# A change to a kernel

A Trainium2 kernel in Tile. Each change is traced through the code before it is run; then its result is given, and at the end why.

## The inputs

From the reference program:

~~~python
kernel_name = 'mk_seq_postln_d2_jaxref_r4_9bc4da'
~~~

The reference program's inputs, by name, type and shape:

~~~text
L0_attn_data: float32 [4, 1024, 1024]
L0_attn_weight: float32 [1024, 1024]
L0_attn_mask: int32 [1024, 1024]
L0_ffn_weight: float32 [1024, 1024]
L0_ffn_bias: float32 [1024]
L0_ffn_lora_A: float32 [3, 16, 1024]
L0_ffn_lora_B: float32 [3, 1024, 16]
L0_ffn_lora_start_indices: int32 [4]
L1_attn_Win: float32 [128, 1024]
L1_attn_bin: float32 [128]
L1_attn_ln1_w: float32 [4, 128]
L1_attn_ln1_b: float32 [4, 128]
L1_attn_phz_re: float32 [4, 128]
L1_attn_phz_im: float32 [4, 128]
L1_attn_lc_re: float32 [4, 128]
L1_attn_lc_im: float32 [4, 128]
L1_attn_sc_lin: float32 [4, 128]
L1_attn_ln2_w: float32 [4, 128]
L1_attn_ln2_b: float32 [4, 128]
L1_attn_W1: float32 [4, 512, 128]
L1_attn_b1: float32 [4, 512]
L1_attn_W2: float32 [4, 128, 512]
L1_attn_b2: float32 [4, 128]
L1_attn_lnl_w: float32 [128]
L1_attn_lnl_b: float32 [128]
L1_attn_Wout: float32 [1024, 128]
L1_attn_bout: float32 [1024]
L1_ffn_W: float32 [1024, 1024]
L1_ffn_b: float32 [1024]
L1_ffn_A: float32 [8, 16, 1024]
L1_ffn_B: float32 [8, 1024, 16]
L1_ffn_router_W: float32 [8, 1024]
L1_ffn_router_b: float32 [8]
~~~

## The kernel

This version passes the check below.

~~~python
from contextlib import ExitStack
from functools import partial
import concourse.bass as bass
import concourse.tile as tile
from concourse import mybir
from concourse._compat import with_exitstack
from concourse.bass import ds
from concourse.masks import make_identity
F32 = mybir.dt.float32
I32 = mybir.dt.int32
AF = mybir.ActivationFunctionType
ALU = mybir.AluOpType
AX = mybir.AxisListType
PSUM = bass.MemoryType.PSUM
P = 128
NB = 4
S = 1024
D = 1024
NT = NB * S // P
TB = S // P
KC = D // P
HF = 512
BLK = 32
N_LORA, R0 = 3, 16
N_EXP, R1 = 8, 16
LORA_SCALE0 = 1.0
LORA_SCALE1 = 2.0
Q_START, Q_STOP = 179, S - 1
DEPTH, DIM, DFF = 4, 128, 512
FC = DFF // P
EPS = 1e-5
U = 512
NU = NB * S // U
HU = U // 2
LAYER = 13
_NAMES = ["ln1_w", "ln1_b", "phz_re", "phz_im", "lc_re", "lc_im", "sc_lin", "ln2_w", "ln2_b", "b2"]
COL = {n: i * DEPTH for i, n in enumerate(_NAMES)}
COL["b1"] = len(_NAMES) * DEPTH
COL["bin"] = COL["b1"] + DEPTH * FC
COL["lnl_w"] = COL["bin"] + 1
COL["lnl_b"] = COL["bin"] + 2
NCOL = COL["bin"] + 3
@with_exitstack
def block_kernel(
    ctx: ExitStack,
    tc: tile.TileContext,
    x_d: bass.AP,
    xT_d: bass.AP,
    w0_d: bass.AP,
    mask_d: bass.AP,
    w1_d: bass.AP,
    bias1_d: bass.AP,
    a1_d: bass.AP,
    b1_d: bass.AP,
    start_d: bass.AP,
    win_d: bass.AP,
    par_d: bass.AP,
    mw1_d: bass.AP,
    mw2_d: bass.AP,
    wout_d: bass.AP,
    bout_d: bass.AP,
    w3_d: bass.AP,
    bias3_d: bass.AP,
    a3_d: bass.AP,
    b3_d: bass.AP,
    rw_d: bass.AP,
    rb_d: bass.AP,
    out_d: bass.AP,
):
    nc = tc.nc
    V, A, G, T = nc.vector, nc.scalar, nc.gpsimd, nc.tensor
    NR0 = N_LORA * R0
    NR1 = N_EXP * R1
    const = ctx.enter_context(tc.tile_pool(name="const", bufs=1))
    small = ctx.enter_context(tc.tile_pool(name="small", bufs=2))
    sb = ctx.enter_context(tc.tile_pool(name="sb", bufs=1))
    def dram(name, shape):
        return tc.dram_tile(shape, F32, name=name)
    a1_s = dram("a1_s", [KC, P, D])
    a3_s = dram("a3_s", [KC, P, D])
    a0q_s = dram("a0q_s", [7, 2, P, 4, HU])
    a1q_s = [dram(f"a1q{b}_s", [7, 2, P, 4, HU]) for b in range(NB)]
    a3q_s = [dram(f"a3q{b}_s", [7, P, 4, HF]) for b in range(NB)]
    lo_s = [dram(f"lo{i}_s", [P, D]) for i in range(4)]
    win_s = dram("win_s", [P, KC, DIM])
    wout_s = dram("wout_s", [P, D])
    bias3_s = dram("bias3_s", [1, D])
    mw_s = [dram(f"mw{l}_s", [P, 2 * DFF]) for l in range(DEPTH)]
    ct_s = [dram(f"ct{l}_s", [P, S]) for l in range(DEPTH)]
    sn_s = [dram(f"sn{l}_s", [P, S]) for l in range(DEPTH)]
    x2_s = [[dram(f"x2_{g}_{i}_s", [P, 2, 4, HU]) for i in range(2)] for g in range(NU)]
    x3_s = [dram(f"x3_{g}_s", [P, 2, 2, 2, 4, P]) for g in range(NU)]
    blocks = const.tile([P, P], F32, name="blocks")
    G.memset(blocks, 0.0)
    for i in range(P // BLK):
        G.memset(blocks[ds(i * BLK, BLK), ds(i * BLK, BLK)], 1.0)
    ident = const.tile([P, P], F32, name="ident")
    make_identity(nc, ident)
    ones = const.tile([P, P], F32, name="ones")
    G.memset(ones, 1.0)
    cen = const.tile([P, P], F32, name="cen")
    V.tensor_scalar(cen, ident, -1.0 / DIM, None, ALU.add)
    avg_d = const.tile([P, 32], F32, name="avg_d")
    G.memset(avg_d, 1.0 / D)
    avg_c = const.tile([P, 32], F32, name="avg_c")
    G.memset(avg_c, 1.0 / DIM)
    eps = const.tile([P, 1], F32, name="eps")
    G.memset(eps, EPS)
    par = const.tile([P, NCOL], F32, name="par")
    nc.sync.dma_start(par, par_d)
    def col(name, i=0):
        return par[:, COL[name] + i : COL[name] + i + 1]
    def cols(name, n=DEPTH):
        return par[:, COL[name] : COL[name] + n]
    rad = const.tile([P, DEPTH], F32, name="rad")
    g1i = const.tile([P, DEPTH], F32, name="g1i")
    g2i = const.tile([P, DEPTH], F32, name="g2i")
    b1c = const.tile([P, DEPTH * FC], F32, name="b1c")
    b2c = const.tile([P, DEPTH], F32, name="b2c")
    binc = const.tile([P, 1], F32, name="binc")
    bias1c = const.tile([P, KC], F32, name="bias1c")
    boutc = const.tile([P, KC], F32, name="boutc")
    csc = const.tile([P, DEPTH, P], F32, name="csc")
    sel = const.tile([P, NB], F32, name="sel")
    own = const.tile([P, N_EXP], F32, name="own")
    rw = const.tile([P, KC, N_EXP], F32, name="rw")
    rb = const.tile([P, N_EXP], F32, name="rb")
    def big(name, shape, tag, bufs):
        return sb.tile(shape, F32, name=name, tag=tag, bufs=bufs)
    def half_tile(name):
        return big(name, [P, U], "act", 8)
    def k8(name, shape):
        return big(name, shape, "k8", 8)
    def whole(name, shape):
        return big(name, shape, "whole", 2)
    def pair(name):
        return big(name, [P, 2, D], "pair", 2)
    def block(name, shape):
        return big(name, shape, "blk", 5)
    def c4(name):
        return big(name, [P, D], "c4", 3)
    stp = ctx.enter_context(tc.tile_pool(name="ps_st", bufs=1, space=PSUM))
    mmp = ctx.enter_context(tc.tile_pool(name="ps_mm", bufs=4, space=PSUM))
    pcp = ctx.enter_context(tc.tile_pool(name="ps_pc", bufs=2, space=PSUM))
    stats = stp.tile([P, 2, HU], F32, name="stats")
    def stat(tag, n):
        return stats[:, ("sd", "sc").index(tag), :n]
    accp = ctx.enter_context(tc.tile_pool(name="ps_acc", bufs=1, space=PSUM))
    def bank():
        return mmp.tile([P, U], F32, name="mm", tag="mm")
    def spot(name):
        return pcp.tile([P, U], F32, name=name, tag="pc")
    def centre_rows(w, n, out=None):
        out = w if out is None else out
        rs = small.tile([P, 1], F32, name="crow", tag="crow", bufs=4)
        k = w.shape[0]
        A.activation(w, w, AF.Identity, accum_out=rs[:k])
        V.tensor_scalar(rs[:k], rs[:k], 1.0 / n, None, ALU.mult)
        V.tensor_scalar(out, w, rs[:k], None, ALU.subtract)
    def rstd_rows(sums, n, avg, tag):
        seg = n // 4
        ps = stat(tag, S // 4)
        for j in range(4):
            T.matmul(
                ps[ds(32 * j, 32), :seg], lhsT=avg, rhs=sums[:, ds(j * seg, seg)],
                start=True, stop=True, tile_position=(0, 32 * j),
            )
        sd = small.tile([P, S // 4], F32, name="sd", tag=tag, bufs=1)
        A.activation(sd[:, :seg], ps[:, :seg], AF.Sqrt, bias=eps)
        V.reciprocal(sd[:, :seg], sd[:, :seg])
        return sd, seg
    def spread(dst, sd, seg):
        for j in range(4):
            G.partition_broadcast(
                dst[:, ds(j * seg, seg)], sd[32 * j : 32 * j + 1, :seg], channels=P
            )
    mark = [None]
    def prep_lora(a_d, b_d, ka, kb, n):
        at = c4("at_raw")
        a = at[:, : KC * n].rearrange("p (c n) -> p c n", n=n)
        nc.sync.dma_start(a, a_d)
        aT = c4("aT")
        for g in range(2):
            tp = spot("aTp")
            for c in range(4):
                T.transpose(tp[:n, ds(c * P, P)], a[:, 4 * g + c, :], ident)
            A.copy(aT[:n, ds(g * HF, HF)], tp[:n, :])
        G.dma_start(lo_s[ka][:n, :], aT[:n, :])
        b = c4("b_raw")
        nc.sync.dma_start(b[:n, :], b_d)
        centre_rows(b[:n, :], D)
        G.dma_start(lo_s[kb][:n, :], b[:n, :])
    prep_lora(a1_d, b1_d, 0, 1, NR0)
    starts = small.tile([P, 4], I32, name="starts", bufs=1)
    nc.sync.dma_start(starts, start_d.partition_broadcast(P))
    startf = small.tile([P, 4], F32, name="startf", bufs=1)
    V.tensor_copy(startf, starts)
    need = small.tile([P, 1], F32, name="need", bufs=1)
    G.memset(need, 2.0)
    for row, n in ((R0, 1), (2 * R0, 2), (64, 0), (64 + R0, 1), (64 + 2 * R0, 2)):
        G.affine_select(
            out=need, in_=need, compare_op=ALU.is_ge, fill=2.0 + n,
            base=row - 1, pattern=[[0, 1]], channel_multiplier=-1,
        )
    for b in range(NB):
        le = small.tile([P, 4], F32, name="le")
        V.tensor_scalar(le, startf, float(b), None, ALU.is_le)
        cnt = small.tile([P, 1], F32, name="cnt")
        V.tensor_reduce(cnt, le, AX.X, ALU.add)
        V.tensor_scalar(
            sel[:, b : b + 1], cnt, need, LORA_SCALE0, ALU.is_equal, ALU.mult
        )
    braw = small.tile([2 * KC, P], F32, name="braw", bufs=1)
    nc.sync.dma_start(braw[:KC, :], bias1_d.rearrange("o (c p) -> (o c) p", p=P))
    nc.sync.dma_start(braw[KC:, :], bout_d.rearrange("o (c p) -> (o c) p", p=P))
    btp = stat("sd", 2 * KC)
    T.transpose(btp, braw, ident[: 2 * KC, : 2 * KC])
    bcol = small.tile([P, 2 * KC], F32, name="bcol", bufs=1)
    V.tensor_copy(bcol, btp)
    def centre_cols(dst, src):
        tot = stat("sd", KC)
        T.matmul(tot, lhsT=ones, rhs=src, start=True, stop=True)
        m = small.tile([P, 1], F32, name="mcol")
        V.tensor_reduce(m, tot, AX.X, ALU.add)
        V.tensor_scalar(m, m, 1.0 / D, None, ALU.mult)
        V.tensor_scalar(dst, src, m, None, ALU.subtract)
    centre_cols(bias1c, bcol[:, :KC])
    SLOTS0 = (0, 5, 4, 1, 6, 2, 3)
    SLOTS1 = (0, 5, 4, 1, 3, 2, 6)
    def left_sums(lo, hi, out, e):
        s1, s2, s3, s4 = out
        e.tensor_tensor(s1, lo[1], hi[1], ALU.add)
        e.tensor_tensor(s2, s1, lo[0], ALU.subtract)
        e.tensor_tensor(s3, lo[0], lo[1], ALU.subtract)
        e.tensor_tensor(s4, hi[0], s2, ALU.subtract)
    def right_sums(lo, hi, out, e):
        t1, t2, t3, t4 = out
        e.tensor_tensor(t1, lo[1], lo[0], ALU.subtract)
        e.tensor_tensor(t2, hi[1], t1, ALU.subtract)
        e.tensor_tensor(t3, hi[1], lo[1], ALU.subtract)
        e.tensor_tensor(t4, hi[0], t2, ALU.subtract)
    def halves(w):
        return [w[:, ds(j * HF, HF)] for j in range(2)]
    def store_operands(q, c, w, s1, s2, s4, dma):
        def put_slot(k, t):
            if len(q.shape) == 5:
                dma(q[k, :, :, c, :].rearrange("o p n -> p o n"),
                    t.rearrange("p (o n) -> p o n", n=HU))
            else:
                dma(q[k, :, c, :], t)
        x, y = halves(w[:, 0, :]), halves(w[:, 1, :])
        for k, t in enumerate((x[0], x[1], y[0], y[1], s1, s2, s4)):
            put_slot(k, t)
    def x_tiles():
        return [k8("xT", [P, U // P, 4, P]) for _ in range(2)]
    xT = x_tiles()
    w0 = [None] * KC
    w0p = []
    first = [bank() for _ in range(4)] + [spot("mm") for _ in range(2)]
    def first_x(c):
        return xT[c // 4][:, :, c % 4, :]
    for n, c in enumerate((0, 4, 1, 5, 2, 6, 3, 7)):
        tag, bufs = (("blk", 5), ("h", 2), ("blk", 5), ("blk", 5))[n % 4]
        mk = sb.tile([P, D], I32, name="mk", tag=tag, bufs=bufs)
        nc.sync.dma_start(mk, mask_d[ds(c * P, P), :])
        if c < 4:
            w0p.append(k8("w0", [P, 2, D]))
        w = w0[c] = w0p[c % 4][:, c // 4, :]
        nc.sync.dma_start(w, w0_d[ds(c * P, P), :])
        nc.sync.dma_start(
            first_x(c), xT_d[ds(0, U // P), :, c, :].rearrange("t p n -> p t n")
        )
        rows = small.tile([P, D // BLK], F32, name="rows", tag="rows")
        V.tensor_reduce(rows, mk.rearrange("p (n j) -> p n j", j=BLK), AX.X, ALU.add)
        sums = stat(("sd", "sc")[n % 2], D // BLK)
        T.matmul(sums, lhsT=blocks, rhs=rows, start=True, stop=True)
        keep = small.tile([P, D // BLK, 1], F32, name="keep", tag="keep")
        V.tensor_scalar(keep.rearrange("p n j -> p (n j)"), sums, 0.0, None, ALU.is_gt)
        w3d = w.rearrange("p (n j) -> p n j", j=BLK)
        V.tensor_tensor(w3d, w3d, keep.to_broadcast([P, D // BLK, BLK]), ALU.mult)
        V.tensor_tensor(w[:, ds(c * P, P)], w[:, ds(c * P, P)], ident, ALU.add)
        centre_rows(w, D)
        for o in range(6):
            T.matmul(
                first[o].rearrange("p (t n) -> p t n", n=P), lhsT=w[:, ds(o * P, P)],
                rhs=first_x(c), start=(n == 0), stop=(n == KC - 1),
            )
    last_pe = [None]
    def in_turn(ins):
        if last_pe[0] is not None:
            tc.add_manual_dep(
                ins.ins, last_pe[0].ins.name,
                mybir.DependencyInfo(
                    mybir.DependencyClass.NoSync, mybir.DependencyReason.DATA
                ),
                reason="dense order",
            )
        last_pe[0] = ins
    def product(ps, lhs, rhs, n):
        for c in range(n):
            ins = T.matmul(ps, lhsT=lhs(c), rhs=rhs(c), start=(c == 0), stop=(c == n - 1))
            if c == 0:
                in_turn(ins)
        return ps
    plan = {}
    taken = {}
    clock = [12]
    def put(at, *pieces):
        plan.setdefault(at, []).extend(pieces)
    def put_in(lo, hi, pieces):
        n, most = len(pieces), 0
        while True:
            free = [k for k in range(lo, hi + 1) for _ in range(most + 1 - taken.get(k, 0))]
            if len(free) >= n:
                break
            most += 1
        for i, piece in enumerate(pieces):
            k = free[i * len(free) // n]
            taken[k] = taken.get(k, 0) + 1
            put(k, piece)
    def tick():
        for piece in plan.pop(clock[0], ()):
            piece()
        clock[0] += 1
    def square_in(z, bias, ssum, start):
        s3 = ssum.rearrange("p (t n) -> p t n", n=HU)
        kw = {} if bias is None else dict(bias=bias)
        if start:
            A.activation(s3, z, AF.Square, **kw)
        else:
            sq = big("sq", [P, U], "sq", 2)
            A.activation(sq.rearrange("p (t n) -> p t n", n=HU), z, AF.Square, **kw)
            V.tensor_tensor(ssum, ssum, sq, ALU.add)
    def norm_rows(ssum):
        rs = big("rs", [P, U], "rs", 2)
        sd, seg = rstd_rows(ssum, U, avg_d, "sd")
        spread(rs, sd, seg)
        return rs
    def z_tiles():
        return [k8("z1", [P, 2, 4, HU]) for _ in range(2)]
    def t_tiles(shape):
        return [k8("tt", [P, 2] + shape) for _ in range(2)]
    def moving(z, t):
        return (z[0][0], t[0][1], t[0][0], t[1][0], z[1][1], z[1][0], t[1][1])
    def t_out(t, cs=None):
        o = [t[0][:, 0], t[0][:, 1], t[1][:, 0], t[1][:, 1]]
        return o if cs is None else [a[:, cs, :] for a in o]
    def project(q, ops, z, after):
        for p in range(2):
            cs = ds(2 * p, 2)
            c11, c12 = z[0][:, 0, cs, :], z[0][:, 1, cs, :]
            c21, c22 = z[1][:, 0, cs, :], z[1][:, 1, cs, :]
            for i in range(7):
                w = block("wq", [P, 4, HU])
                nc.sync.dma_start(w, q[SLOTS0[i], p])
                ps = bank().rearrange("p (o n) -> p o n", n=HU)
                for o in range(2):
                    product(ps[:, o, :], lambda c: w[:, c, ds(o * P, P)], ops[i], 4)
                if i == 0:
                    A.copy(c11, ps)
                elif i == 1:
                    V.tensor_tensor(c21, ps, c11, ALU.add)
                elif i == 2:
                    V.tensor_tensor(c12, ps, c21, ALU.add)
                elif i == 3:
                    V.tensor_tensor(c22, ps, c12, ALU.add)
                    V.tensor_tensor(c21, ps, c21, ALU.add)
                elif i == 4:
                    V.tensor_tensor(c12, ps, c12, ALU.add)
                elif i == 5:
                    V.tensor_tensor(c11, ps, c11, ALU.add)
                    after(p, 0)
                else:
                    V.tensor_tensor(c21, ps, c21, ALU.add)
                    after(p, 1)
                tick()
    def load_x(g):
        x = x_tiles()
        for j in range(2):
            mark[0] = nc.sync.dma_start(
                x[j],
                xT_d[ds(g * (U // P), U // P), :, ds(4 * j, 4), :].rearrange("t p c n -> p t c n"),
            )
        quarter = [[x[j][:, ds(2 * h, 2)] for h in range(2)] for j in range(2)]
        t = t_tiles([2, 4, P])
        right_sums(quarter[0], quarter[1], t_out(t), G)
        return [
            (lambda a: lambda c: a[:, :, c, :])(a) for a in moving(quarter, [[k[:, 0], k[:, 1]] for k in t])
        ]
    def mixed(z, t):
        q = [[z[j][:, h] for h in range(2)] for j in range(2)]
        return [
            (lambda a: lambda c: a[:, c, :])(a) for a in moving(q, [[k[:, 0], k[:, 1]] for k in t])
        ]
    def stage0(ops):
        ssum, z, t = big("ssum", [P, U], "ssum", 2), z_tiles(), t_tiles([4, HU])
        def after(p, j):
            cs = ds(2 * p, 2)
            for c in range(2 * p, 2 * p + 2):
                square_in(z[j][:, :, c, :], None, ssum, p == 0 and j == 0 and c == 0)
            if j:
                right_sums(
                    [z[0][:, h, cs, :] for h in range(2)], [z[1][:, h, cs, :] for h in range(2)],
                    t_out(t, cs), (G, V)[p],
                )
        project(a0q_s, ops, z, after)
        return mixed(z, t), norm_rows(ssum)
    def finish_ln(z, ssum, bias):
        rs = norm_rows(ssum)
        for c in range(KC):
            r = rs if len(z[c].shape) == 2 else rs.rearrange("p (t n) -> p t n", n=HU)
            V.scalar_tensor_tensor(z[c], z[c], bias[:, c : c + 1], r, ALU.add, ALU.mult)
    def stage1(g, ops, rs, q):
        ssum = big("ssum", [P, U], "ssum", 2)
        z = [whole("z2", [P, 2, 4, HU]) for _ in range(2)]
        r4 = rs.rearrange("p (t o n) -> p t o n", o=1, n=HU).to_broadcast([P, 2, 2, HU])
        def after(p, j):
            y = z[j][:, :, ds(2 * p, 2), :]
            V.tensor_tensor(y, y, r4, ALU.mult)
            for c in range(2 * p, 2 * p + 2):
                k = 4 * j + c
                square_in(z[j][:, :, c, :], bias1c[:, k : k + 1], ssum, k == 0)
        project(q, ops, z, after)
        chunks = [z[c // 4][:, :, c % 4, :] for c in range(KC)]
        finish_ln(chunks, ssum, bias1c)
        for j in range(2):
            nc.sync.dma_start(x2_s[g][j], z[j])
        def into():
            if g % 2 == 0:
                hs[g // 2] = big("h", [P, S], "h", 2)
            win = c4("win")
            nc.sync.dma_start(win, win_s.rearrange("p c n -> p (c n)"))
            ps = spot("hp")
            product(
                ps.rearrange("p (t n) -> p t n", n=HU),
                lambda c: win[:, ds(c * DIM, DIM)], lambda c: chunks[c], KC,
            )
            A.activation(hs[g // 2][:, ds((g % 2) * U, U)], ps, AF.Identity, bias=binc)
        return into
    def leave(g):
        st, z = {}, []
        def piece(o):
            if o == 0:
                st["w"] = c4("wout")
                nc.sync.dma_start(st["w"], wout_s)
                st["sum"] = big("ssum", [P, U], "ssum", 2)
            y = half_tile("x3")
            nc.sync.dma_start(
                y.rearrange("p (t n) -> p t n", n=HU), x2_s[g][o // 4][:, :, o % 4, :]
            )
            ps = product(
                spot("mo"), lambda _: st["w"][:, ds(o * P, P)],
                lambda _: hs[g // 2][:, ds((g % 2) * U, U)], 1,
            )
            V.tensor_tensor(y, ps, y, ALU.add)
            square_in(
                y.rearrange("p (t n) -> p t n", n=HU), boutc[:, o : o + 1], st["sum"], o == 0
            )
            z.append(y)
            if o == KC - 1:
                done()
        def done():
            finish_ln(z, st["sum"], boutc)
            if g % 2 == 0:
                qs[g // 2] = small.tile([P, 2, KC], F32, name="qs", tag="qs")
            lo, hi = ((Q_START, U), (0, Q_STOP - U))[g % 2]
            for c in range(KC):
                for i in range(2):
                    nc.sync.dma_start(
                        x3_s[g][:, i, c // 4, :, c % 4, :],
                        z[c][:, ds(i * HU, HU)].rearrange("p (m n) -> p m n", n=P),
                    )
                junk = big("sq", [P, U], "sq", 2)
                A.activation(
                    junk[:, lo:hi], z[c][:, lo:hi], AF.Identity,
                    accum_out=qs[g // 2][:, g % 2, c : c + 1],
                )
        return [partial(piece, o) for o in range(KC)]
    def route(qs):
        q = small.tile([P, KC], F32, name="q", tag="q")
        V.tensor_tensor(q, qs[:, 0, :], qs[:, 1, :], ALU.add)
        V.tensor_scalar(q, q, 1.0 / (Q_STOP - Q_START), None, ALU.mult)
        lg = stat("sd", N_EXP)
        for c in range(KC):
            qr = small.tile([P, P], F32, name="qr", tag="qr")
            V.tensor_scalar(qr, ones, q[:, c : c + 1], None, ALU.mult)
            T.matmul(lg, lhsT=qr, rhs=rw[:, c, :], start=(c == 0), stop=(c == KC - 1))
        e = small.tile([P, N_EXP], F32, name="e", tag="e")
        V.tensor_tensor(e, lg, rb, ALU.add)
        mx = small.tile([P, 1], F32, name="mx", tag="mx")
        V.tensor_reduce(mx, e, AX.X, ALU.max)
        V.tensor_scalar(e, e, mx, None, ALU.subtract)
        A.activation(e, e, AF.Exp)
        tot = small.tile([P, 1], F32, name="tot", tag="tot")
        V.tensor_reduce(tot, e, AX.X, ALU.add)
        V.reciprocal(tot, tot)
        V.tensor_tensor(e, e, own, ALU.mult)
        mine = small.tile([P, 1], F32, name="mine", tag="mine")
        V.tensor_reduce(mine, e, AX.X, ALU.add)
        g = small.tile([P, 1], F32, name="gate", tag="gate")
        V.tensor_scalar(g, mine, tot, LORA_SCALE1, ALU.mult, ALU.mult)
        return g
    def stage3(g, wq, bias3):
        for i in range(2):
            x = [block("x3", [P, 2, 4, P]) for _ in range(2)]
            for j in range(2):
                nc.sync.dma_start(x[j], x3_s[g][:, i, j])
            s12, s4 = (block("s", [P, 2, 4, P]) for _ in range(2))
            left_sums(
                [x[0][:, m] for m in range(2)], [x[1][:, m] for m in range(2)],
                (s12[:, 0], s12[:, 1], x[0][:, 1], s4[:, 0]), G,
            )
            ops = (
                x[0][:, 0], s12[:, 1], s12[:, 0], x[0][:, 1], s4[:, 0], x[1][:, 0], x[1][:, 1]
            )
            z = whole("z4", [P, 2, D])
            (c11, c12), (c21, c22) = (halves(z[:, m, :]) for m in range(2))
            bl, br = halves(bias3)
            st = small.tile([P, 2, 2], F32, name="st4", tag="st4", bufs=4)
            def squares(m, n):
                sq = big("sq", [P, U], "sq", 2)
                A.activation(
                    sq, z[:, m, ds(n * HF, HF)], AF.Square, accum_out=st[:, m, n : n + 1]
                )
            for k in range(7):
                ps = product(bank(), lambda c: ops[k][:, c, :], lambda c: wq[k][:, c, :], 4)
                if k == 0:
                    V.tensor_tensor(c11, ps, bl, ALU.add)
                    V.tensor_tensor(c12, ps, br, ALU.add)
                elif k == 1:
                    V.tensor_tensor(c21, ps, c12, ALU.add)
                elif k == 2:
                    V.tensor_tensor(c12, ps, c21, ALU.add)
                    G.tensor_tensor(c21, c21, bl, ALU.add)
                    G.tensor_tensor(c21, c21, br, ALU.subtract)
                elif k == 3:
                    V.tensor_tensor(c22, ps, c12, ALU.add)
                    squares(1, 1)
                    V.tensor_tensor(c21, ps, c21, ALU.add)
                elif k == 4:
                    V.tensor_tensor(c12, ps, c12, ALU.add)
                    squares(0, 1)
                elif k == 5:
                    V.tensor_tensor(c11, ps, c11, ALU.add)
                    squares(0, 0)
                else:
                    V.tensor_tensor(c21, ps, c21, ALU.add)
                    squares(1, 0)
                tick()
            for m in range(2):
                r = small.tile([P, 1], F32, name="r4", tag="r4", bufs=4)
                V.tensor_scalar(st[:, m, 1:2], st[:, m, 1:2], 1.0 / D, EPS, ALU.mult, ALU.add)
                A.activation(r, st[:, m, 0:1], AF.Sqrt, bias=st[:, m, 1:2], scale=1.0 / D)
                V.reciprocal(r, r)
                V.tensor_scalar(z[:, m, :], z[:, m, :], r, None, ALU.mult)
                nc.sync.dma_start(out_d[ds(g * U + (2 * i + m) * P, P), :], z[:, m, :])
    def merge(w_of, ka, kb, n, gate, sums, q, dma):
        st = {}
        at = (0, 64) if n <= 64 else (0, 0)
        def start():
            st["a"], st["b"] = aT, b = c4("aT"), c4("b")
            for k in sorted(set(at)):
                nc.sync.dma_start(aT[ds(k, n), :], lo_s[ka][:n, :])
                nc.sync.dma_start(b[ds(k, n), :], lo_s[kb][:n, :])
                V.tensor_scalar(b[ds(k, n), :], b[ds(k, n), :], gate(k), None, ALU.mult)
        def add(c, i, js):
            if "a" not in st:
                start()
            if c not in st:
                st[c] = w_of(c)
            for j in js:
                k = at[j]
                ps = product(
                    spot("mg"), lambda _: st["a"][ds(k, n), ds((4 * i + c) * P, P)],
                    lambda _: st["b"][ds(k, n), ds(j * HF, HF)], 1,
                )
                w = st[c][:, i, ds(j * HF, HF)]
                V.tensor_tensor(w, w, ps, ALU.add)
            if i and 1 in js:
                w = st[c]
                s1, s2, s4 = (half_tile("s") for _ in range(3))
                x = halves(w[:, 0, :])
                sums(x, halves(w[:, 1, :]), (s1, s2, x[1], s4), V)
                store_operands(q, c, w, s1, s2, s4, dma)
        if n <= 64:
            return [partial(add, c, i, (0, 1)) for c in range(4) for i in range(2)]
        return [partial(add, c, i, (j,)) for c in range(4) for i in range(2) for j in range(2)]
    def reload(src, c):
        w = pair("w")
        for i in range(2):
            nc.sync.dma_start(w[:, i, :], src[4 * i + c])
        return w
    def channel_rs(h):
        sq = big("csq", [P, S], "t", 2)
        A.activation(sq, h, AF.Square)
        sd, seg = rstd_rows(sq, S, avg_c, "sc")
        rs = big("crs", [P, S], "t", 2)
        spread(rs, sd, seg)
        return rs
    def sequence(b, at):
        st = {}
        def first(l):
            st["ct"], st["sn"] = ct, sn = big("ct", [P, S], "ct", 1), big("sn", [P, S], "sn", 1)
            nc.sync.dma_start(ct, ct_s[l])
            nc.sync.dma_start(sn, sn_s[l])
            st["mw"] = big("mw", [P, 2 * DFF], "mw", 1)
            nc.sync.dma_start(st["mw"], mw_s[l])
            y = channel_rs(hs[b])
            V.tensor_tensor(y, hs[b], y, ALU.mult)
            A.activation(y, y, AF.Silu, bias=col("ln1_b", l), scale=col("ln1_w", l))
            st["u"] = u = big("u", [P, S], "t", 2)
            decay = rad[:, l : l + 1].to_broadcast([P, S])
            V.tensor_tensor(u, ct, y, ALU.mult)
            V.tensor_tensor_scan(u, decay, u, g1i[:, l : l + 1], ALU.mult, ALU.add)
            V.tensor_tensor(y, sn, y, ALU.mult)
            V.tensor_tensor_scan(y, decay, y, g2i[:, l : l + 1], ALU.mult, ALU.add)
            V.tensor_tensor(u, ct, u, ALU.mult)
            V.tensor_tensor(y, sn, y, ALU.mult)
            V.tensor_tensor(u, u, y, ALU.add)
        def convolved(l):
            for j in range(2):
                js = ds(j * HF, HF)
                cv = spot("cv")
                T.matmul(cv, lhsT=csc[:, l, :], rhs=st["u"][:, js], start=True, stop=True)
                V.tensor_tensor(hs[b][:, js], hs[b][:, js], cv, ALU.add)
        def second(l):
            st["y"] = y = channel_rs(hs[b])
            V.tensor_tensor(y, hs[b], y, ALU.mult)
        def forward(l, step):
            mw, items = st["mw"], range(2 * FC)
            for n in items[2 * step - 2 : 2 * step] if step else ():
                j, f = divmod(n, FC)
                if f == 0:
                    st["o"] = accp.tile([P, HF], F32, name="o2", tag="o2")
                T.matmul(
                    st["o"], lhsT=mw[:, ds(DFF + f * DIM, DIM)], rhs=st[n],
                    start=(f == 0), stop=(f == FC - 1),
                )
                if f == FC - 1:
                    hj = hs[b][:, ds(j * HF, HF)]
                    V.scalar_tensor_tensor(hj, st["o"], b2c[:, l : l + 1], hj, ALU.add, ALU.add)
            for n in items[2 * step : 2 * step + 2]:
                j, f = divmod(n, FC)
                a = spot("a_ps")
                T.matmul(
                    a, lhsT=mw[:, ds(f * P, P)], rhs=st["y"][:, ds(j * HF, HF)],
                    start=True, stop=True,
                )
                st[n] = s = big("a_sb", [P, HF], "a_sb", 4)
                A.activation(s, a, AF.Silu, bias=b1c[:, l * FC + f : l * FC + f + 1])
        def final():
            y = channel_rs(hs[b])
            V.tensor_tensor(hs[b], hs[b], y, ALU.mult)
        for l in range(DEPTH):
            base = int(at + LAYER * l)
            put(base, partial(first, l))
            put(base + 5, partial(convolved, l))
            put(base + 6, partial(second, l))
            for step in range(FC + 1):
                put(base + 8 + step, partial(forward, l, step))
            for k in (5, 8, 9, 10, 11, 12):
                taken[base + k] = taken.get(base + k, 0) + 1
        put(int(at + LAYER * DEPTH), final)
    hs, qs = {}, {}
    def adapt1(b, w_of=None, dma=nc.sync.dma_start):
        return merge(
            w_of or partial(reload, a1_s), 0, 1, NR0, lambda k: sel[ds(k, NR0), b : b + 1],
            left_sums, a1q_s[b], dma,
        )
    def adapt3(b):
        return merge(
            partial(reload, a3_s), 2, 3, NR1, lambda k: route(qs[b]),
            right_sums, a3q_s[b], nc.sync.dma_start,
        )
    def after_final(b):
        return 56 * (b + 1) + 5 + LAYER * DEPTH + 2
    for b in range(NB):
        sequence(b, 56 * (b + 1) + 5)
    for g in range(NU):
        at = 28 * g + 31
        taken[at] = taken.get(at, 0) + 1
    for b in range(NB):
        if b:
            put_in(56 * b - 12, 56 * b + 6, adapt1(b))
        at = after_final(b)
        put_in(at, at + (23, 15)[b == 3], leave(2 * b) + leave(2 * b + 1))
        put_in(*((at + 25, at + 41) if b < 3 else (299, 306)), adapt3(b))
    ssum0 = big("ssum", [P, U], "ssum", 2)
    z1, t1 = z_tiles(), t_tiles([4, HU])
    def evict0(o, ps):
        z = z1[o // 4][:, :, o % 4, :]
        A.copy(z, ps.rearrange("p (t n) -> p t n", n=HU))
        square_in(z, None, ssum0, o == 0)
    for o in range(6):
        evict0(o, first[o])
    def prep_weight(dst, src, c, tile_of):
        w = tile_of("w")
        for i in range(2):
            k, wi = 4 * i + c, w[:, i, :]
            mark[0] = nc.sync.dma_start(wi, src[ds(k * P, P), :])
            V.tensor_tensor(wi[:, ds(k * P, P)], wi[:, ds(k * P, P)], ident, ALU.add)
            centre_rows(wi, D)
            G.dma_start(dst[k], wi)
        return w
    w1p = [
        prep_weight(a1_s, w1_d, c, pair if c < 2 else lambda n: whole(n, [P, 2, D]))
        for c in range(4)
    ]
    pieces = adapt1(0, lambda c: w1p[c], G.dma_start)
    for o in (6, 7):
        ps = bank()
        product(
            ps.rearrange("p (t n) -> p t n", n=P), lambda c: w0[c][:, ds(o * P, P)], first_x, KC
        )
        evict0(o, ps)
        for piece in pieces[4 * (o - 6) : 4 * (o - 5)]:
            piece()
        clock[0] += 1
    quarter = [[z1[j][:, h] for h in range(2)] for j in range(2)]
    right_sums(quarter[0], quarter[1], t_out(t1), V)
    rs1 = norm_rows(ssum0)
    win = c4("win_raw")
    win3 = win.rearrange("p (c n) -> p c n", n=DIM)
    nc.sync.dma_start(win3, win_d)
    wr = small.tile([P, KC, 1], F32, name="wr", bufs=1)
    V.tensor_reduce(wr.rearrange("p c o -> p (c o)"), win3, AX.X, ALU.add)
    V.tensor_scalar(wr, wr, 1.0 / DIM, None, ALU.mult)
    V.tensor_tensor(win3, win3, wr.to_broadcast([P, KC, DIM]), ALU.subtract)
    G.dma_start(win_s, win3)
    for dst, src, n in ((binc, cols("bin", 1), 1), (b2c, cols("b2"), DEPTH)):
        cp = stat("sd", DEPTH)
        T.matmul(cp[:, :n], lhsT=cen, rhs=src, start=True, stop=True)
        V.tensor_copy(dst, cp[:, :n])
    for c in range(4):
        w = w0p[c]
        x = halves(w[:, 0, :])
        s1, s2, s4 = (half_tile("s") for _ in range(3))
        left_sums(x, halves(w[:, 1, :]), (s1, s2, x[1], s4), G)
        store_operands(a0q_s, c, w, s1, s2, s4, G.dma_start)
    def enter(g, ops, rs):
        put(28 * g + 31, stage1(g, ops, rs, a1q_s[g // 2]))
    nxt = load_x(1)
    enter(0, mixed(z1, t1), rs1)
    with tc.issue_after(mark[0].ins):
        for l in range(DEPTH):
            V.tensor_scalar(csc[:, l, :], cen, col("sc_lin", l), None, ALU.mult)
            mw = c4("mw_raw")
            nc.sync.dma_start(mw[:, :DFF], mw1_d[l])
            bp = stat("sd", FC)
            for f in range(FC):
                T.matmul(
                    bp[:, f : f + 1], lhsT=mw[:, ds(f * P, P)], rhs=col("ln2_b", l),
                    start=True, stop=True,
                )
            V.tensor_tensor(
                b1c[:, ds(l * FC, FC)], par[:, ds(COL["b1"] + l * FC, FC)], bp, ALU.add
            )
            V.tensor_scalar(mw[:, :DFF], mw[:, :DFF], col("ln2_w", l), None, ALU.mult)
            m2 = mw[:, DFF:].rearrange("p (f n) -> p f n", n=DIM)
            nc.sync.dma_start(m2, mw2_d[l])
            mr = small.tile([P, FC, 1], F32, name="mr")
            V.tensor_reduce(mr.rearrange("p f o -> p (f o)"), m2, AX.X, ALU.add)
            V.tensor_scalar(mr, mr, 1.0 / DIM, None, ALU.mult)
            V.tensor_tensor(m2, m2, mr.to_broadcast([P, FC, DIM]), ALU.subtract)
            G.dma_start(mw_s[l], mw)
        wo = c4("wout_raw")
        nc.sync.dma_start(wo, wout_d)
        op = stat("sd", KC)
        for c in range(KC):
            T.matmul(
                op[:, c : c + 1], lhsT=wo[:, ds(c * P, P)], rhs=col("lnl_b"),
                start=True, stop=True,
            )
        V.tensor_tensor(bcol[:, KC:], bcol[:, KC:], op, ALU.add)
        centre_cols(boutc, bcol[:, KC:])
        V.tensor_scalar(wo, wo, col("lnl_w"), None, ALU.mult)
        centre_rows(wo, D)
        G.dma_start(wout_s, wo)
        NLV = 10
        pc = small.tile([P, NLV, DEPTH], F32, name="pc", bufs=1)
        ps = small.tile([P, NLV, DEPTH], F32, name="ps", bufs=1)
        def new(tag, bufs=None):
            return small.tile([P, DEPTH], F32, name=tag, tag=tag, bufs=bufs)
        re, im = cols("phz_re"), cols("phz_im")
        m, t0, t1 = new("m", 1), new("t0"), new("t1")
        V.tensor_scalar(t0, re, -1.0, None, ALU.mult)
        V.tensor_tensor(m, re, t0, ALU.max)
        V.tensor_tensor(m, m, im, ALU.max)
        V.tensor_scalar(t1, im, -1.0, None, ALU.mult)
        V.tensor_tensor(m, m, t1, ALU.max)
        ms, a, b = new("ms", 1), new("a", 1), new("b", 1)
        V.tensor_scalar(ms, m, 1e-30, None, ALU.max)
        V.reciprocal(ms, ms)
        V.tensor_tensor(a, re, ms, ALU.mult)
        V.tensor_tensor(b, im, ms, ALU.mult)
        def sumsq(dst, u, v):
            w = new("sq4")
            V.tensor_tensor(dst, u, u, ALU.mult)
            V.tensor_tensor(w, v, v, ALU.mult)
            V.tensor_tensor(dst, dst, w, ALU.add)
        q, z, nrm, inv = new("q4", 1), new("z", 1), new("nrm", 1), new("inv", 1)
        sumsq(q, a, b)
        V.tensor_scalar(z, q, 1e-20, None, ALU.is_lt)
        V.tensor_tensor(a, a, z, ALU.add)
        V.tensor_tensor(q, q, z, ALU.add)
        A.activation(nrm, q, AF.Sqrt)
        V.reciprocal(inv, nrm)
        V.tensor_tensor(inv, inv, q, ALU.mult)
        V.tensor_tensor(nrm, nrm, inv, ALU.add)
        V.tensor_scalar(nrm, nrm, 0.5, None, ALU.mult)
        V.reciprocal(inv, nrm)
        V.tensor_tensor(pc[:, 0, :], a, inv, ALU.mult)
        V.tensor_tensor(ps[:, 0, :], b, inv, ALU.mult)
        V.tensor_tensor(nrm, nrm, m, ALU.mult)
        A.activation(rad, nrm, AF.Tanh)
        def unit(c, s):
            f = new("f")
            sumsq(f, c, s)
            V.tensor_scalar(f, f, -0.5, 1.5, ALU.mult, ALU.add)
            V.tensor_tensor(c, c, f, ALU.mult)
            V.tensor_tensor(s, s, f, ALU.mult)
        unit(pc[:, 0, :], ps[:, 0, :])
        for k in range(1, NLV):
            c0, s0, c1, s1 = pc[:, k - 1, :], ps[:, k - 1, :], pc[:, k, :], ps[:, k, :]
            w, v = new("w"), new("v")
            V.tensor_tensor(w, s0, s0, ALU.mult)
            V.tensor_tensor(v, c0, c0, ALU.mult)
            V.tensor_tensor(c1, v, w, ALU.subtract)
            V.scalar_tensor_tensor(s1, c0, 2.0, s0, ALU.mult, ALU.mult)
            unit(c1, s1)
        w, v = new("w"), new("v")
        V.tensor_tensor(w, pc[:, 0, :], cols("lc_re"), ALU.mult)
        V.tensor_tensor(v, ps[:, 0, :], cols("lc_im"), ALU.mult)
        V.tensor_tensor(g1i, w, v, ALU.subtract)
        w, v = new("w"), new("v")
        V.tensor_tensor(w, pc[:, 0, :], cols("lc_im"), ALU.mult)
        V.tensor_tensor(v, ps[:, 0, :], cols("lc_re"), ALU.mult)
        V.tensor_tensor(w, w, v, ALU.add)
        V.tensor_scalar(g2i, w, -1.0, None, ALU.mult)
        for l in range(DEPTH):
            ct, sn = big("ct", [P, S], "ct", 1), big("sn", [P, S], "sn", 1)
            V.memset(ct[:, 0:1], 1.0)
            V.memset(sn[:, 0:1], 0.0)
            for k in range(NLV):
                n = 1 << k
                ck, sk = pc[:, k, l : l + 1], ps[:, k, l : l + 1]
                lo, hi = ds(0, n), ds(n, n)
                w1t = big("w1t", [P, S], "t", 2)
                V.tensor_scalar(w1t[:, :n], sn[:, lo], sk, None, ALU.mult)
                V.scalar_tensor_tensor(
                    ct[:, hi], ct[:, lo], ck, w1t[:, :n], ALU.mult, ALU.subtract
                )
                w2t = big("w2t", [P, S], "t", 2)
                V.tensor_scalar(w2t[:, :n], ct[:, lo], sk, None, ALU.mult)
                V.scalar_tensor_tensor(
                    sn[:, hi], sn[:, lo], ck, w2t[:, :n], ALU.mult, ALU.add
                )
            G.dma_start(ct_s[l], ct)
            G.dma_start(sn_s[l], sn)
        G.memset(own, 1.0)
        G.affine_select(
            out=own, in_=own, compare_op=ALU.is_ge, fill=0.0,
            base=0, pattern=[[-R1, N_EXP]], channel_multiplier=1,
        )
        G.affine_select(
            out=own, in_=own, compare_op=ALU.is_ge, fill=0.0,
            base=R1 - 1, pattern=[[R1, N_EXP]], channel_multiplier=-1,
        )
        nc.sync.dma_start(rw, rw_d)
        nc.sync.dma_start(rb, rb_d.partition_broadcast(P))
    ops, rs = stage0(nxt)
    nxt = load_x(2)
    enter(1, ops, rs)
    with tc.issue_after(mark[0].ins):
        prep_lora(a3_d, b3_d, 2, 3, NR1)
        b3r = c4("b3r")[:1, :]
        nc.sync.dma_start(b3r, bias3_d)
        centre_rows(b3r, D)
        G.dma_start(bias3_s, b3r)
        for c in range(4):
            prep_weight(a3_s, w3_d, c, pair)
    for g in range(2, NU):
        ops, rs = stage0(nxt)
        if g + 1 < NU:
            nxt = load_x(g + 1)
        enter(g, ops, rs)
    bias3 = big("bias3", [P, D], "bias3", 1)
    nc.sync.dma_start(bias3, bias3_s.partition_broadcast(P))
    for g in range(NU):
        if g % 2 == 0:
            wq = []
            for k in range(7):
                w = k8("w3q", [P, 4, HF])
                nc.sync.dma_start(w, a3q_s[g // 2][SLOTS1[k]])
                wq.append(w)
        stage3(g, wq, bias3)
    assert not plan
def _layout(inputs):
    import numpy as np
    g = {k: np.asarray(v) for k, v in inputs.items()}
    def chunked(w):
        return w.reshape(w.shape[0], KC, P).transpose(2, 1, 0)
    x = g["L0_attn_data"].reshape(NB * S, D)
    p = {k[len("L1_attn_"):]: v for k, v in g.items() if k.startswith("L1_attn_")}
    par = [p[n].T for n in _NAMES]
    par.append(p["b1"].reshape(DEPTH * FC, P).T)
    par += [p[n].reshape(DIM, 1) for n in ("bin", "lnl_w", "lnl_b")]
    arrays = {
        "x": x,
        "xT": x.reshape(NT, P, KC, P).transpose(0, 3, 2, 1),
        "w0": g["L0_attn_weight"].T,
        "mask": g["L0_attn_mask"].T,
        "w1": g["L0_ffn_weight"].T,
        "bias1": g["L0_ffn_bias"].reshape(1, D),
        "a1": chunked(g["L0_ffn_lora_A"].reshape(N_LORA * R0, D)),
        "b1": g["L0_ffn_lora_B"].transpose(0, 2, 1).reshape(N_LORA * R0, D),
        "starts": g["L0_ffn_lora_start_indices"].reshape(1, 4),
        "win": chunked(p["Win"]),
        "par": np.concatenate(par, axis=1),
        "mw1": p["W1"].transpose(0, 2, 1),
        "mw2": p["W2"].reshape(DEPTH, DIM, FC, P).transpose(0, 3, 2, 1),
        "wout": p["Wout"].T,
        "bout": p["bout"].reshape(1, D),
        "w3": g["L1_ffn_W"].T,
        "bias3": g["L1_ffn_b"].reshape(1, D),
        "a3": chunked(g["L1_ffn_A"].reshape(N_EXP * R1, D)),
        "b3": g["L1_ffn_B"].transpose(0, 2, 1).reshape(N_EXP * R1, D),
        "rw": chunked(g["L1_ffn_router_W"]),
        "rb": g["L1_ffn_router_b"].reshape(1, N_EXP),
    }
    return {f"in_{k}_dram": np.ascontiguousarray(v) for k, v in arrays.items()}
def kernel(**inputs):
    import concourse.bacc as _bacc
    from concourse.bass_utils import run_bass_kernel_spmd as _run
    nc = _bacc.Bacc("TRN2", target_bir_lowering=False, num_devices=1)
    arrays = _layout(inputs)
    args = [
        nc.dram_tensor(n, a.shape, mybir.dt.from_np(a.dtype), kind="ExternalInput").ap()
        for n, a in arrays.items()
    ]
    args.append(nc.dram_tensor("out_0_dram", (NB * S, D), F32, kind="ExternalOutput").ap())
    with tile.TileContext(nc) as tc:
        block_kernel(tc, *args)
    r = _run(nc, [arrays], core_ids=[0])
    return r.results[0]["out_0_dram"].reshape(NB, S, D)
~~~

## The check

Each version is built for the chip and then run in the instruction-level simulator with its race detector on. The run must end, and the outputs must be finite and agree with the reference within bounds. A version can fail by a data race, a semaphore race, a deadlock, NaN or inf, wrong values, a read of memory that it has not written, or a refusal by the build. The simulator fills memory that was never written with NaN and refuses most reads of bytes that still belong to an earlier tile. Tile gives a tile its slot at its first write; tiles of one tag take their slots in the order in which the code first writes them, while other ready work may be reordered; a deadlock over slots is found when the kernel is built. The race detector takes semaphore waits and drains, with what follows from them, as order. Queue order serves between TensorE's matmuls and transposes, except in the row-tile case below; on another engine it does not order a compute instruction's write after an earlier compute instruction's read, whatever the distance. It also counts as data races, when nothing orders them, two engines on one PSUM bank and 32-partition quadrant, reads included; two matmuls from different row tiles of one tiling mode into one bank and quadrant; and two Pool instructions in which different Q7 cores both read or both write the same 16 partitions, the cores being counted from each operand's start partition. A wait on an engine's compute instruction covers its earlier compute instructions. Most reads of SBUF or PSUM bytes last written under another tensor's name are refused, padding included.

## Change 1, to the kernel above

~~~diff
--- before.py
+++ after.py
@@ -430,7 +430,7 @@
                 hs[g // 2] = big("h", [P, S], "h", 2)
             win = c4("win")
             nc.sync.dma_start(win, win_s.rearrange("p c n -> p (c n)"))
-            ps = spot("hp")
+            ps = bank()
             product(
                 ps.rearrange("p (t n) -> p t n", n=HU),
                 lambda c: win[:, ds(c * DIM, DIM)], lambda c: chunks[c], KC,
@@ -449,7 +449,7 @@
                 y.rearrange("p (t n) -> p t n", n=HU), x2_s[g][o // 4][:, :, o % 4, :]
             )
             ps = product(
-                spot("mo"), lambda _: st["w"][:, ds(o * P, P)],
+                bank(), lambda _: st["w"][:, ds(o * P, P)],
                 lambda _: hs[g // 2][:, ds((g % 2) * U, U)], 1,
             )
             V.tensor_tensor(y, ps, y, ALU.add)
@@ -571,7 +571,7 @@
             for j in js:
                 k = at[j]
                 ps = product(
-                    spot("mg"), lambda _: st["a"][ds(k, n), ds((4 * i + c) * P, P)],
+                    bank(), lambda _: st["a"][ds(k, n), ds((4 * i + c) * P, P)],
                     lambda _: st["b"][ds(k, n), ds(j * HF, HF)], 1,
                 )
                 w = st[c][:, i, ds(j * HF, HF)]
@@ -667,24 +667,28 @@
             w_of or partial(reload, a1_s), 0, 1, NR0, lambda k: sel[ds(k, NR0), b : b + 1],
             left_sums, a1q_s[b], dma,
         )
-    def adapt3(b):
-        return merge(
-            partial(reload, a3_s), 2, 3, NR1, lambda k: route(qs[b]),
+    def adapt3(b, lo, hi):
+        gate = {}
+        def weigh():
+            gate[0] = route(qs[b])
+        put(lo, weigh)
+        put_in(lo + 3, hi, merge(
+            partial(reload, a3_s), 2, 3, NR1, lambda k: gate[0],
             right_sums, a3q_s[b], nc.sync.dma_start,
-        )
+        ))
     def after_final(b):
-        return 56 * (b + 1) + 5 + LAYER * DEPTH + 2
+        return 56 * (b + 1) + 7 + LAYER * DEPTH + 2
     for b in range(NB):
-        sequence(b, 56 * (b + 1) + 5)
+        sequence(b, 56 * (b + 1) + 7)
     for g in range(NU):
-        at = 28 * g + 31
+        at = 28 * g + 33
         taken[at] = taken.get(at, 0) + 1
     for b in range(NB):
         if b:
             put_in(56 * b - 12, 56 * b + 6, adapt1(b))
         at = after_final(b)
         put_in(at, at + (23, 15)[b == 3], leave(2 * b) + leave(2 * b + 1))
-        put_in(*((at + 25, at + 41) if b < 3 else (299, 306)), adapt3(b))
+        adapt3(b, *((at + 26, at + 43) if b < 3 else (299, 307)))
     ssum0 = big("ssum", [P, U], "ssum", 2)
     z1, t1 = z_tiles(), t_tiles([4, HU])
     def evict0(o, ps):
@@ -706,7 +710,7 @@
         prep_weight(a1_s, w1_d, c, pair if c < 2 else lambda n: whole(n, [P, 2, D]))
         for c in range(4)
     ]
-    pieces = adapt1(0, lambda c: w1p[c], G.dma_start)
+    pieces = adapt1(0, lambda c: w1p[c], A.dma_start)
     for o in (6, 7):
         ps = bank()
         product(
@@ -736,16 +740,17 @@
         x = halves(w[:, 0, :])
         s1, s2, s4 = (half_tile("s") for _ in range(3))
         left_sums(x, halves(w[:, 1, :]), (s1, s2, x[1], s4), G)
-        store_operands(a0q_s, c, w, s1, s2, s4, G.dma_start)
+        store_operands(a0q_s, c, w, s1, s2, s4, A.dma_start)
     def enter(g, ops, rs):
-        put(28 * g + 31, stage1(g, ops, rs, a1q_s[g // 2]))
-    nxt = load_x(1)
-    enter(0, mixed(z1, t1), rs1)
-    with tc.issue_after(mark[0].ins):
-        for l in range(DEPTH):
+        put(28 * g + 33, stage1(g, ops, rs, a1q_s[g // 2]))
+    def mw_prep(l):
+        def load():
             V.tensor_scalar(csc[:, l, :], cen, col("sc_lin", l), None, ALU.mult)
-            mw = c4("mw_raw")
+            st["mw"] = mw = c4("mw_raw")
             nc.sync.dma_start(mw[:, :DFF], mw1_d[l])
+            nc.sync.dma_start(mw[:, DFF:].rearrange("p (f n) -> p f n", n=DIM), mw2_d[l])
+        def work():
+            mw = st["mw"]
             bp = stat("sd", FC)
             for f in range(FC):
                 T.matmul(
@@ -757,25 +762,33 @@
             )
             V.tensor_scalar(mw[:, :DFF], mw[:, :DFF], col("ln2_w", l), None, ALU.mult)
             m2 = mw[:, DFF:].rearrange("p (f n) -> p f n", n=DIM)
-            nc.sync.dma_start(m2, mw2_d[l])
             mr = small.tile([P, FC, 1], F32, name="mr")
             V.tensor_reduce(mr.rearrange("p f o -> p (f o)"), m2, AX.X, ALU.add)
             V.tensor_scalar(mr, mr, 1.0 / DIM, None, ALU.mult)
             V.tensor_tensor(m2, m2, mr.to_broadcast([P, FC, DIM]), ALU.subtract)
             G.dma_start(mw_s[l], mw)
-        wo = c4("wout_raw")
-        nc.sync.dma_start(wo, wout_d)
-        op = stat("sd", KC)
-        for c in range(KC):
-            T.matmul(
-                op[:, c : c + 1], lhsT=wo[:, ds(c * P, P)], rhs=col("lnl_b"),
-                start=True, stop=True,
-            )
-        V.tensor_tensor(bcol[:, KC:], bcol[:, KC:], op, ALU.add)
-        centre_cols(boutc, bcol[:, KC:])
-        V.tensor_scalar(wo, wo, col("lnl_w"), None, ALU.mult)
-        centre_rows(wo, D)
-        G.dma_start(wout_s, wo)
+        st = {}
+        return load, work
+    def wout_prep():
+        def load():
+            st["wo"] = wo = c4("wout_raw")
+            nc.sync.dma_start(wo, wout_d)
+        def work():
+            wo = st["wo"]
+            op = stat("sd", KC)
+            for c in range(KC):
+                T.matmul(
+                    op[:, c : c + 1], lhsT=wo[:, ds(c * P, P)], rhs=col("lnl_b"),
+                    start=True, stop=True,
+                )
+            V.tensor_tensor(bcol[:, KC:], bcol[:, KC:], op, ALU.add)
+            centre_cols(boutc, bcol[:, KC:])
+            V.tensor_scalar(wo, wo, col("lnl_w"), None, ALU.mult)
+            centre_rows(wo, D)
+            G.dma_start(wout_s, wo)
+        st = {}
+        return load, work
+    def tables():
         NLV = 10
         pc = small.tile([P, NLV, DEPTH], F32, name="pc", bufs=1)
         ps = small.tile([P, NLV, DEPTH], F32, name="ps", bufs=1)
@@ -868,17 +881,24 @@
         )
         nc.sync.dma_start(rw, rw_d)
         nc.sync.dma_start(rb, rb_d.partition_broadcast(P))
-    ops, rs = stage0(nxt)
-    nxt = load_x(2)
-    enter(1, ops, rs)
-    with tc.issue_after(mark[0].ins):
+    def last_prep():
         prep_lora(a3_d, b3_d, 2, 3, NR1)
         b3r = c4("b3r")[:1, :]
         nc.sync.dma_start(b3r, bias3_d)
         centre_rows(b3r, D)
         G.dma_start(bias3_s, b3r)
-        for c in range(4):
-            prep_weight(a3_s, w3_d, c, pair)
+    for n, (load, work) in enumerate([mw_prep(l) for l in range(DEPTH)] + [wout_prep()]):
+        put(24 + 4 * n, load)
+        put(28 + 4 * n, work)
+    put(27, tables)
+    put(66, last_prep)
+    for c in range(4):
+        put(70 + 5 * c, partial(prep_weight, a3_s, w3_d, c, pair))
+    nxt = load_x(1)
+    enter(0, mixed(z1, t1), rs1)
+    ops, rs = stage0(nxt)
+    nxt = load_x(2)
+    enter(1, ops, rs)
     for g in range(2, NU):
         ops, rs = stage0(nxt)
         if g + 1 < NU:
~~~

### Trace

1. Hunks in order.
- `into`, `leave` and `merge` take `bank()` (ps_mm, tag `mm`, 4 slots) instead of `spot(...)` (ps_pc, 2 slots).
- `adapt3` becomes a planner: `weigh` at `lo`, merge pieces over `lo + 3`..`hi`.
- `after_final`, `sequence` and the `into` ticks move 2 later.
- The `adapt3` ranges become `at + 26, at + 43`, or 299, 307.
- Operand stores move from Pool to ScalarE DMA.
- `mw_prep`, `wout_prep`, `tables`, `last_prep` and `prep_weight` run from ticks. Among the tags they touch are `c4` (3 slots) and `pair` (2), beside small tiles.

2. PSUM moves. Each new `bank()` tile is [P, 512] fp32, one bank. Its readers are ScalarE in `into` and VectorE in the others, and its reader follows it in the same piece. In `project`, one `mm` tile is made, consumed, and only then does `tick()` run. Four slots with one short-lived tile at a time cannot run out in isolation. The bank total is unchanged: 1 + 4 + 2 + 1 = 8.

3. DMA moves. `A.dma_start(q[k,...], t)` is a plain fp32 copy, legal from ScalarE. Its waits are generated by Tile, and the later `nc.sync.dma_start(w, q[...])` reads DRAM tiles that Tile tracks. Closed.

4. Clock. It starts at 12 and goes to 14 after outputs 6 and 7. `enter(0)` evaluates `stage1(0)` first: 14 ticks, 14..27. Then `put(33, into)` happens at clock 28. `stage0(1)` takes 28..41, `stage1(1)` 42..55. In general clock is 28(g+1) when `into(g)` is put at 28g+33, in the future. `load` 0 at 24, `tables` at 27 and `work` 0 at 28 come after they are put at 14. No piece is missed here.

5. Are the prepared values ready? `rad`, `g1i`, `ct_s` come from `tables` at 27. `mw_s[3]` comes at 40, `wout_s` and `boutc` at 44. `sequence(0)` starts at 63 and `leave(0)` after 117. `binc` and `win_s` precede tick 14. `a3_s` comes at 70, 75, 80, 85, and `lo_s[2..3]` at 66; `adapt3(0)` starts at 146. All written first, under the same names.

6. Lifetime of `hs`. Tag `h` has 2 slots. `hs[2]` is made at 145 and `leave(0)`, `leave(1)` lie in 117..140. `hs[3]` is made at 201, with leaves in 173..196. Closed.

7. Early `c4` use. mw tiles do not overlap, since on a shared tick each `work` is listed before the next `load`, and `win` at 33 makes two. `adapt1(1)` runs over 44..62; tick 61 is taken, leaving 18 free, and picks are 44, 46, 48, 50, 53, 55, 57, 59. At 44 the merge piece was put first, so `wout_raw` + `aT` + `b` is exactly 3, and the `wout` work afterwards needs no `c4` slot. `into(1)` at 61 and `last_prep` at 66 come after 59. Fits.

8. Does a later pair of merges overlap? Each merge holds `aT` and `b` from its first piece to its last, because every `add` reads `st["a"]` and `st["b"]`.
- `after_final(0)` = 56+7+52+2 = 117, so `adapt3(0, 143, 160)` calls `put_in(146, 160, 16 pieces)`.
- `sequence(1)` has base 119; layer bases 145 and 158 mark 150, 153..157, and 163, 166..170.
- With most=0, 9 ticks are free, under 16. With most=1 the list has 9·2+6 = 24 entries: 146 146 147 147 148 148 149 149 150 151 151 152 152 153 154 155 156 157 158 158 159 159 160 160.
- Index i·24//16 gives 146 146 147 148 149 149 151 151 152 153 155 156 158 158 159 160. The last piece is at 160.

9. `adapt1(3)` is `put_in(156, 174, 8 pieces)`, planned after these.
- Taken: 156→2, 157→1, 158→2, 159→1, 160→1, 163 and 166..170→1. `leave(2)+leave(3)` over 173..196 has only 15 untaken ticks for 16 pieces, so it goes to most=1 and adds 173 (now 2) and 174 (now 1).
- With most=0 the free ticks are 161, 162, 164, 165, 171, 172: six, under 8.
- With most=1 the list begins 157, 159, 160, 161, 161, 162, and has 22 entries. Indices 0, 2, 5 give 157, 160, 162.
- So the first `adapt1(3)` piece, which runs `start()`, is at 157.

10. Same computation before the change. `adapt3(0)` spans 140..156 with its last piece at 156. `adapt1(3)` over 156..174 had enough ticks at most=0 (157 to 160, 162, 163 and more), so it began at 157, after the other merge ended. The overlap is therefore new.

11. At 157. `adapt3(0)` owns `aT` and `b`, still read by pieces at 158, 158, 159, 160. `start()` of `adapt1(3)` makes `aT` in the third slot, then `b`, a fourth `c4` tile with `bufs` 3. Its first write, `nc.sync.dma_start(b[ds(k, n), :], ...)`, waits for a release of one of `adapt3(0)`'s tiles.

12. Can the scheduler escape by running pieces 158..160 first? The `product` in the 157 piece reads the new `b` as `rhs`. Each first matmul has `in_turn(ins)`, a dependency on the previous product's first matmul, so the products at 158 follow the one at 157. The `mm` tag gives the same order, since those pieces' banks are first written after the 157 bank. The circle is: new `b` waits for the old tile's release; that needs products at 158..160; they wait for the 157 product; it waits for new `b`. No schedule breaks it.

13. Other places. `adapt3(1)` spans 202..216 with no `adapt1` there. `weigh` uses a two-slot `gate` tile, read once in `start()`. In `pair`, one weight tile per merge gives two. Neither changes the finding.

14. Weighing: the moved DMAs, PSUM tags and prep order close. The `c4` demand of four at tick 157, against three slots, is fixed by the plan arithmetic and closed into a circle by the dense PE order. The forecast is a slot deadlock, expected to be found at build.

Verdict before the run: it deadlocks (chance of passing: 4 in 100).

### Result

The version deadlocked.

~~~text
DeadlockException: Deadlock detected!
Tile b_5018 (needed by I-5020, InstDMACopy from kernel.py::564) is waiting for a slot of tag 'c4' of pool 'sb' (bufs=3); all of that tag's slots are held by aT_4685, aT_5017, b_4686.
Tile w_5185 (needed by I-5186, InstDMACopy from kernel.py::591) is waiting for a slot of tag 'pair' of pool 'sb' (bufs=2); all of that tag's slots are held by w_5025, w_5076.
Tile wq_5194 (needed by I-5195, InstDMACopy from kernel.py::355) is waiting for a slot of tag 'blk' of pool 'sb' (bufs=5); all of that tag's slots are held by wq_5034, wq_5085, wq_5105, wq_5161, wq_5173.
Tile ct_6018 (needed by I-6020, InstDMACopy from kernel.py::604) is waiting for a slot of tag 'ct' (without tag= or offset=, a tile's tag is its name) of pool 'sb' (bufs=1); all of that tag's slots are held by ct_5594.
Tile sn_6019 (needed by I-6021, InstDMACopy from kernel.py::605) is waiting for a slot of tag 'sn' (without tag= or offset=, a tile's tag is its name) of pool 'sb' (bufs=1); all of that tag's slots are held by sn_5595.
Tile mw_6022 (needed by I-6023, InstDMACopy from kernel.py::607) is waiting for a slot of tag 'mw' (without tag= or offset=, a tile's tag is its name) of pool 'sb' (bufs=1); all of that tag's slots are held by mw_5598.
If the tiles on a line above must be live at the same time, raise bufs= for their tag or give some of them another tag.
  line 962, in kernel: with tile.TileContext(nc) as tc:
~~~

## Trying a fix

Step 11 found this: b_5018 is the fourth `c4` tile, behind aT_4685, b_4686 and aT_5017. `adapt1(3)` must start after 160. The same retiming puts `weigh` (299) before `leave(7)` ends (300), and `into(7)` (229) past the banks that `z4` keeps waiting.

~~~diff
--- before.py
+++ after.py
@@ -682,11 +682,11 @@
         sequence(b, 56 * (b + 1) + 7)
     for g in range(NU):
-        at = 28 * g + 33
+        at = 28 * g + (33, 29)[g == NU - 1]
         taken[at] = taken.get(at, 0) + 1
     for b in range(NB):
         if b:
-            put_in(56 * b - 12, 56 * b + 6, adapt1(b))
+            put_in(56 * b - 7, 56 * b + 6, adapt1(b))
         at = after_final(b)
-        put_in(at, at + (23, 15)[b == 3], leave(2 * b) + leave(2 * b + 1))
+        put_in(at, at + (23, 13)[b == 3], leave(2 * b) + leave(2 * b + 1))
         adapt3(b, *((at + 26, at + 43) if b < 3 else (299, 307)))
     ssum0 = big("ssum", [P, U], "ssum", 2)
@@ -743,5 +743,5 @@
         store_operands(a0q_s, c, w, s1, s2, s4, A.dma_start)
     def enter(g, ops, rs):
-        put(28 * g + 33, stage1(g, ops, rs, a1q_s[g // 2]))
+        put(28 * g + (33, 29)[g == NU - 1], stage1(g, ops, rs, a1q_s[g // 2]))
     def mw_prep(l):
         def load():
~~~

`adapt1(3)` now takes 161 to 172, between `adapt3(0)` and `leave(2)`; `adapt1(1)` ends at 60 and `adapt1(2)` at 116. The last leave ends at 298, before `weigh`. `into(7)` at 225 frees both `z2` tiles with two `mm` banks waiting, so a third slot serves it. The remaining risk is an unseen ordering fault in the moved preparation; the slot counts favour a pass. Chance of passing: 77 in 100.

The patched version passed the check.

The pass confirms that the patched windows build and run clean in the simulator; it was not run on a chip. No run tested the hunks alone, so the `weigh` and `into(7)` faults rest on the code. "must start after 160" is too strong: tick 160 would do, since the last `adapt3(0)` piece is listed first there. The patch cures the fault, giving up five ticks of each `adapt1` window, two of the last leave window and the later tick of `into(7)`.

## Why change 1 failed

Piece groups that hold tiles from first to last must not together need more slots than their tag has, where `in_turn` fixes the order of their products. The rule comes from `bufs` 3 and that chain. Before the change the windows protected the lines: `adapt3(0)` ended on 156 and `adapt1(3)` began on 157. This is a real cycle, found before any program exists.

On a chip. The build stops while the instructions are being ordered, so no program exists and nothing reaches a chip.

The trace in hindsight. The forecast was right; steps 8, 9, 11 and 12 decided it, and recounted they hold, as does the old schedule of step 10. Step 5 has one false phrase: "`leave(0)` after 117". Its first piece runs at 117 itself, still after the preparation at 44. Step 13 looked at other slots, but not at `weigh` on 299 against the last leave on 300, nor at `into(7)` on 229, after `stage3` starts at 224. So step 14 was wrong that the PSUM tags close: step 2 counted `mm` tiles in isolation, but by 229 `stage3` has asked for six of them against four slots, and the first is read only once `z4` gets a slot that `into(7)` must free. The failing build stopped first, so it did not run the ScalarE stores and PSUM moves; the patched version ran them and passed.

To carry over. When a change moves the tick windows of planned pieces, recompute the first and last tick of each piece group that holds tiles throughout, and add up its tag's slots wherever groups overlap, above all where the products are chained in order. Check too that each reader's piece still comes after its writer's, on a later tick or later in the list of the same tick.
